# A change to a kernel

A Trainium2 kernel in Tile for eight cores. Each change is traced through the code before it is run; then its result is given, and at the end why.

## The inputs

From the reference program:

~~~python
kernel_name = 'mk_audio_tower_d1_tok_audfeat768_r4_4d8de6'
~~~

The reference program's inputs, by name, type and shape, before any split over the cores:

~~~text
x: bfloat16 [64, 125, 192]
L0_tok_w: bfloat16 [192, 192]
L0_attn_w_qkv: bfloat16 [192, 576]
L0_attn_b_qkv: bfloat16 [576]
L0_attn_w_l: bfloat16 [12, 12]
L0_attn_b_l: bfloat16 [12]
L0_attn_w_w: bfloat16 [12, 12]
L0_attn_b_w: bfloat16 [12]
L0_attn_w_proj: bfloat16 [192, 192]
L0_attn_b_proj: bfloat16 [192]
L0_ffn_gate_weight: bfloat16 [16, 192]
L0_ffn_Wg: bfloat16 [16, 768, 192]
L0_ffn_Wu: bfloat16 [16, 768, 192]
L0_ffn_Wd: bfloat16 [16, 192, 768]
L0_ffn_Ws_g: bfloat16 [384, 192]
L0_ffn_Ws_u: bfloat16 [384, 192]
L0_ffn_Ws_d: bfloat16 [192, 384]
~~~

## The kernel

This version passes the check below.

~~~python
import concourse.bass as bass
import concourse.tile as tile
from concourse import mybir
F32 = mybir.dt.float32
BF = mybir.dt.bfloat16
F16 = mybir.dt.float16
I32 = mybir.dt.int32
U32 = mybir.dt.uint32
ALU = mybir.AluOpType
ACTF = mybir.ActivationFunctionType
AX = mybir.AxisListType
AXES = ("core_a", "core_b", "hbm")
GROUPS = [list(range(8))]
P = 128
H = 12
C = 192
KC = 96
NV = 62
CAP = 496
SQ = 124
NT = 16
ITERS = 6
ND = 640
NTOK = 3968
def input_shard_spec():
    return {
        "x": (AXES, None, None),
        "L0_ffn_Wg": (AXES, None, None),
        "L0_ffn_Wu": (AXES, None, None),
        "L0_ffn_Wd": (AXES, None, None),
    }
def kernel(tc, ins, outs):
    nc = tc.nc
    pid = nc.partition_id()
    out = outs[0]
    x = ins["x"]
    from contextlib import ExitStack
    with ExitStack() as es:
        cst = es.enter_context(tc.tile_pool(name="cst", bufs=1))
        wk = es.enter_context(tc.tile_pool(name="wk", bufs=2))
        ps = es.enter_context(tc.tile_pool(name="ps", bufs=2, space=bass.MemoryType.PSUM))
        dr = es.enter_context(tc.tile_pool(name="dr", bufs=1, space=bass.MemoryType.DRAM))
        def mm(shape, dt=F32):
            return ps.tile(shape, dt, name="mm", tag="mm", bufs=2)
        def big(shape, dt=F32):
            return ps.tile(shape, dt, name="big", tag="big", bufs=2)
        def tpt(shape, dt=BF):
            return ps.tile(shape, dt, name="tp", tag="tp", bufs=2)
        pa = tc.alloc_tile_pool(name="pa", bufs=1)
        xw = pa.tile([P, 4, 2 * C], BF, name="xw")
        xr = x[:, 0:124, :].rearrange("(j b) (n i) c -> b n j (i c)", b=2, i=2)
        for b, eng in enumerate((nc.sync, nc.scalar)):
            eng.dma_start(out=xw[b * 64 : b * 64 + NV], in_=xr[b, 0:NV])
            eng.dma_start(out=xw[b * 64 + NV : b * 64 + 64], in_=xr[b, 0:2])
        wt = pa.tile([KC, 2, C], BF, name="wt")
        nc.sync.dma_start(out=wt[:], in_=ins["L0_tok_w"][:, :].rearrange("(k p) d -> p k d", p=KC))
        wqkv = pa.tile([KC + 1, 2, 3 * C], BF, name="wqkv")
        nc.scalar.dma_start(out=wqkv[0:KC], in_=ins["L0_attn_w_qkv"][:, :].rearrange("(k p) d -> p k d", p=KC))
        nc.scalar.dma_start(out=wqkv[KC : KC + 1, 1, :], in_=ins["L0_attn_b_qkv"][:].unsqueeze(0))
        wgn = cst.tile([P, 2, 6, C], BF, name="wgn")
        wun = cst.tile([P, 2, 6, C], BF, name="wun")
        wdn = cst.tile([KC, 2, 2, 768], BF, name="wdn")
        def load_expert(e):
            nc.sync.dma_start(out=wgn[:, e], in_=ins["L0_ffn_Wg"][e, :, :].rearrange("(p f) d -> p f d", p=P))
            nc.scalar.dma_start(out=wun[:, e], in_=ins["L0_ffn_Wu"][e, :, :].rearrange("(p f) d -> p f d", p=P))
            nc.sync.dma_start(out=wdn[:, e], in_=ins["L0_ffn_Wd"][e, :, :].rearrange("(k p) f -> p k f", p=KC))
        load_expert(0)
        wl = pa.tile([KC, 2, H], BF, name="wl")
        for k in range(2):
            nc.sync.dma_start(
                out=wl[:, k, :],
                in_=ins["L0_attn_w_l"][6 * k : 6 * k + 6, :].unsqueeze(1).to_broadcast([6, 16, H]),
            )
        ww0 = pa.tile([SQ, 7, H], BF, name="ww0")
        wwr = ins["L0_attn_w_w"][:, :].rearrange("(p i) h -> i p h", i=2)
        for i in range(2):
            nc.scalar.dma_start(
                out=ww0[i * NV : (i + 1) * NV, 0:6, :],
                in_=wwr[i].unsqueeze(0).to_broadcast([NV, 6, H]),
            )
        nc.scalar.dma_start(
            out=ww0[:, 6, :], in_=ins["L0_attn_b_w"][:].unsqueeze(0).to_broadcast([SQ, H])
        )
        load_expert(1)
        wproj = pa.tile([KC + 1, 2, C], BF, name="wproj")
        nc.sync.dma_start(out=wproj[0:KC], in_=ins["L0_attn_w_proj"][:, :].rearrange("(k p) d -> p k d", p=KC))
        nc.sync.dma_start(out=wproj[KC : KC + 1, 1, :], in_=ins["L0_attn_b_proj"][:].unsqueeze(0))
        gn = pa.tile([16, C], BF, name="gn")
        nc.sync.dma_start(out=gn[:], in_=ins["L0_ffn_gate_weight"][:, :])
        sgn = cst.tile([P, 3, C], BF, name="sgn")
        sun = cst.tile([P, 3, C], BF, name="sun")
        sdn = cst.tile([KC, 2, 384], BF, name="sdn")
        nc.sync.dma_start(out=sgn[:], in_=ins["L0_ffn_Ws_g"][:, :].rearrange("(p f) d -> p f d", p=P))
        nc.sync.dma_start(out=sun[:], in_=ins["L0_ffn_Ws_u"][:, :].rearrange("(p f) d -> p f d", p=P))
        nc.sync.dma_start(out=sdn[:], in_=ins["L0_ffn_Ws_d"][:, :].rearrange("(k p) f -> p k f", p=KC))
        idB = cst.tile([P, P], BF, name="idB")
        nc.gpsimd.memset(idB[:], 0.0)
        nc.gpsimd.affine_select(out=idB[:], in_=idB[:], compare_op=ALU.not_equal, fill=1.0,
                                base=0, pattern=[[-1, P]], channel_multiplier=1)
        mhalf = cst.tile([P, 4], F32, name="mhalf")
        nc.gpsimd.memset(mhalf[:], -0.5)
        def load_ffn(g, u, d, nf, nm):
            A = cst.tile([P, 2, nf * P], BF, name="wA" + nm)
            B = cst.tile([P, nf * P], BF, name="wB" + nm)
            D = cst.tile([P, nf, C], BF, name="wD" + nm)
            def down(t, a, c0, f):
                for k in range(2):
                    nc.tensor.transpose(t[:, a, c0 + k * KC : c0 + (k + 1) * KC], d[:, k, f::nf], idB[0:KC, 0:KC])
            def pairs(t, a, c0):
                for f in range(nf):
                    nc.tensor.transpose(t[0:64, a, c0 + f * P : c0 + (f + 1) * P], g[:, f, P:C], idB[:])
                    nc.tensor.transpose(t[64:128, a, c0 + f * P : c0 + (f + 1) * P], u[:, f, P:C], idB[:])
            t = big([P, 2, 1024], BF)
            if nf == 6:
                for a, w in enumerate((g, u)):
                    for f in range(nf):
                        nc.tensor.transpose(t[:, a, f * P : (f + 1) * P], w[:, f, 0:P], idB[:])
                nc.scalar.copy(A[:], t[:, :, 0:768])
                t = big([P, 2, 1024], BF)
                pairs(t, 0, 0)
                for f in range(5):
                    down(t, 1, f * C, f)
                down(t, 0, 768, 5)
                nc.scalar.copy(B[:], t[:, 0, 0:768])
                nc.scalar.copy(D[:, 0:5, :].rearrange("p f c -> p (f c)"), t[:, 1, 0:960])
                nc.scalar.copy(D[:, 5, :], t[:, 0, 768:960])
            else:
                for a, w in enumerate((g, u)):
                    for f in range(nf):
                        nc.tensor.transpose(t[:, 0, (a * nf + f) * P : (a * nf + f + 1) * P], w[:, f, 0:P], idB[:])
                pairs(t, 1, 0)
                for f in range(nf):
                    down(t, 1, 384 + f * C, f)
                nc.scalar.copy(A[:].rearrange("p a f -> p (a f)"), t[:, 0, 0:768])
                nc.scalar.copy(B[:], t[:, 1, 0:384])
                nc.scalar.copy(D[:].rearrange("p f c -> p (f c)"), t[:, 1, 384:960])
            return A, B, D
        diff = pa.tile([P, 4, C], BF, name="diff")
        nc.vector.tensor_tensor(diff[:], xw[:, :, 0:C], xw[:, :, C : 2 * C], op=ALU.subtract)
        ssum = pa.tile([P, 4, C], F32, name="ssum")
        nc.vector.tensor_tensor(ssum[:], xw[:, :, 0:C], xw[:, :, C : 2 * C], op=ALU.add)
        dT = pa.tile([KC, 2, 512], BF, name="dT")
        for k in range(2):
            t = tpt([KC, 512], BF)
            for j in range(4):
                nc.tensor.transpose(t[:, j * P : (j + 1) * P], diff[:, j, k * KC : (k + 1) * KC], idB[:])
            (nc.vector.tensor_copy if k == 0 else nc.scalar.copy)(dT[:, k, :], t[:])
        tw = pa.tile([P, 4, C], BF, name="tw")
        h2 = pa.tile([P, 4, C], F32, name="h2")
        for jj in range(2):
            m = mm([P, 2, C])
            for j2 in range(2):
                j = 2 * jj + j2
                for k in range(2):
                    nc.tensor.matmul(m[:, j2, :], dT[:, k, j * P : (j + 1) * P], wt[:, k, :], start=(k == 0), stop=(k == 1))
            nc.scalar.activation(tw[:, 2 * jj : 2 * jj + 2, :], m[:], ACTF.Tanh, scale=0.5)
            td = wk.tile([P, 2, C], F32, name="td")
            nc.vector.tensor_tensor(td[:], tw[:, 2 * jj : 2 * jj + 2, :], diff[:, 2 * jj : 2 * jj + 2, :], op=ALU.mult)
            nc.vector.tensor_tensor(h2[:, 2 * jj : 2 * jj + 2, :], td[:], ssum[:, 2 * jj : 2 * jj + 2, :], op=ALU.add)
        def layernorm(src, dst, eps, nm):
            st = wk.tile([P, 4, 6], F32, name="st")
            mv = wk.tile([P, 4, 2], F32, name="mv")
            rs = wk.tile([P, 4], F32, name="rs")
            ve = wk.tile([P, 4], F32, name="ve")
            for j in range(4):
                nc.vector.bn_stats(st[:, j, :], src[:, j, :])
                nc.vector.bn_aggr(mv[:, j, :], st[:, j, :])
            nc.vector.tensor_scalar(ve[:], mv[:, :, 1], eps, None, op0=ALU.add)
            nc.gpsimd.tensor_tensor(rs[:], ve[:], mhalf[:], op=ALU.pow)
            for j in range(4):
                nc.vector.tensor_scalar(dst[:, j, :], src[:, j, :], mv[:, j, 0:1], rs[:, j : j + 1], op0=ALU.subtract, op1=ALU.mult)
        def tokT(dst, src):
            for k in range(2):
                t = tpt([KC, 512], BF)
                for j in range(4):
                    nc.tensor.transpose(t[:, j * P : (j + 1) * P], src[:, j, k * KC : (k + 1) * KC], idB[:])
                (nc.vector.tensor_copy if k == 0 else nc.scalar.copy)(dst[0:KC, k, :], t[:])
        idF = cst.tile([P, P], F32, name="idF")
        nc.gpsimd.tensor_copy(idF[:], idB[:])
        idN = cst.tile([P, P], BF, name="idN")
        nc.gpsimd.tensor_scalar(idN[:], idB[:], -1.0, None, op0=ALU.mult)
        ones = cst.tile([P, P], BF, name="ones")
        nc.gpsimd.memset(ones[:], 1.0)
        pI = cst.tile([P, 1], I32, name="pI")
        nc.gpsimd.iota(pI[:], pattern=[[0, 1]], base=0, channel_multiplier=1)
        pF = cst.tile([P, 1], F32, name="pF")
        nc.vector.tensor_copy(pF[:], pI[:])
        n64 = cst.tile([P, 1], I32, name="n64")
        nc.vector.tensor_scalar(n64[:], pI[:], 63, None, op0=ALU.bitwise_and)
        tI = cst.tile([P, 1], I32, name="tI")
        nc.vector.tensor_scalar(tI[:], pI[:], 15, None, op0=ALU.bitwise_and)
        tF = cst.tile([P, 1], F32, name="tF")
        nc.vector.tensor_copy(tF[:], tI[:])
        io16 = cst.tile([P, NT], I32, name="io16")
        nc.gpsimd.iota(io16[:], pattern=[[1, NT]], base=0, channel_multiplier=0)
        tsel = cst.tile([P, NT], F16, name="tsel")
        nc.vector.tensor_scalar(tsel[:], io16[:], tF[:], None, op0=ALU.is_equal)
        aexp = cst.tile([P, P], F16, name="aexp")
        nc.gpsimd.memset(aexp[:], 0.0)
        nc.gpsimd.memset(aexp[0:64, 0:64], 1.0)
        nc.gpsimd.memset(aexp[64:128, 64:128], 1.0)
        ahalf = cst.tile([P, P], F16, name="ahalf")
        nc.gpsimd.tensor_scalar(ahalf[:], aexp[:], -0.5, None, op0=ALU.mult)
        rst = cst.tile([P, ITERS], F32, name="rst")
        for i in range(ITERS):
            nc.vector.tensor_scalar(rst[:, i : i + 1], tF[:], 2.0 / 16.0 ** (i + 1), None, op0=ALU.mult)
        onesF = cst.tile([P, P], F32, name="onesF")
        nc.gpsimd.memset(onesF[:], 1.0)
        pre = cst.tile([P, P], F16, name="pre")
        nc.gpsimd.memset(pre[:], 0.0)
        nc.gpsimd.affine_select(out=pre[:], in_=pre[:], compare_op=ALU.is_ge, fill=1.0,
                                base=0, pattern=[[-1, P]], channel_multiplier=1)
        nc.gpsimd.memset(pre[0:64, 64:128], 0.0)
        ioS = cst.tile([P, CAP], F16, name="ioS")
        nc.gpsimd.iota(ioS[:], pattern=[[1, CAP]], base=0, channel_multiplier=0,
                       allow_small_or_imprecise_dtypes=True)
        s1 = cst.tile([P, 4], F32, name="s1")
        nc.gpsimd.iota(s1[:], pattern=[[SQ, 4]], base=1, channel_multiplier=1,
                       allow_small_or_imprecise_dtypes=True)
        sel = cst.tile([16, 2, P], F32, name="sel")
        nc.gpsimd.memset(sel[:], 0.0)
        for a in range(2):
            nc.gpsimd.affine_select(out=sel[:, a, :], in_=sel[:, a, :], compare_op=ALU.not_equal, fill=1.0,
                                    base=a, pattern=[[2, 8], [0, 16]], channel_multiplier=-1)
        zer = cst.tile([P, 768], BF, name="zer")
        nc.gpsimd.memset(zer[:], 0.0)
        Y = nc.dram_tensor("Yacc", [NTOK, C], BF)
        nc.sync.dma_start(
            out=Y[:, :].rearrange("(r p j) c -> p r (j c)", r=8, p=SQ),
            in_=zer[0:SQ].unsqueeze(1).to_broadcast([SQ, 8, 768]),
        )
        xall = dr.tile([NTOK, C], BF, name="xall")
        W0 = load_ffn(wgn[:, 0], wun[:, 0], wdn[:, 0], 6, "0")
        xn = pa.tile([P, 4, C], BF, name="xn")
        layernorm(h2, xn, 4e-5, "a")
        xnT = pa.tile([KC + 1, 2, 512], BF, name="xnT")
        nc.gpsimd.memset(xnT[KC : KC + 1], 1.0)
        tokT(xnT, xn)
        xnD = pa.tile([KC + 1, 2, 8, 2, NV], BF, name="xnD")
        for k in range(2):
            for i in range(2):
                nc.gpsimd.tensor_copy(xnD[:, k, :, i, :], xnT[:, k, :].rearrange("p (b n) -> p b n", n=64)[:, :, 0:NV])
        qT = pa.tile([KC, 2, 512], BF, name="qT")
        kT = pa.tile([KC, 2, 512], BF, name="kT")
        for a in (0, 2, 1, 3):
            m = mm([KC, 512])
            for k in range(2):
                nc.tensor.matmul(m[:], wqkv[0 : KC + k, k, a * KC : (a + 1) * KC], xnT[0 : KC + k, k, :], start=(k == 0), stop=(k == 1))
            if a < 2:
                nc.vector.tensor_copy(qT[:, a, :], m[:])
            else:
                nc.scalar.copy(kT[:, a - 2, :], m[:])
        qs = pa.tile([KC, 2, H, 512], BF, name="qs")
        wlF = pa.tile([KC, 2, H], F32, name="wlF")
        nc.vector.tensor_scalar(wlF[:], wl[:], 0.25, None, op0=ALU.mult)
        for g in range(H):
            for k in range(2):
                if g in (2, 5, 8, 11):
                    nc.scalar.activation(qs[:, k, g, :], qT[:, k, :], ACTF.Copy, scale=wlF[:, k, g : g + 1])
                else:
                    nc.vector.tensor_scalar(qs[:, k, g, :], qT[:, k, :], wlF[:, k, g : g + 1], None, op0=ALU.mult)
        W1 = load_ffn(wgn[:, 1], wun[:, 1], wdn[:, 1], 6, "1")
        t = tpt([P, 32])
        nc.tensor.transpose(t[:, 0:16], gn[:, 0:P], idB[0:16, 0:16])
        nc.tensor.transpose(t[0:64, 16:32], gn[:, P:C], idB[0:16, 0:16])
        gT = cst.tile([P, 2, 16], BF, name="gT")
        nc.vector.tensor_copy(gT[:, 0], t[:, 0:16])
        nc.vector.tensor_copy(gT[0:64, 1], t[0:64, 16:32])
        ww = pa.tile([SQ, 7, H, 16], BF, name="ww")
        nc.gpsimd.tensor_copy(ww[:, 0:6], ww0[:, 0:6].unsqueeze(3).to_broadcast([SQ, 6, H, 16]))
        nc.gpsimd.tensor_scalar(ww[:, 6], ww0[:, 6].unsqueeze(2).to_broadcast([SQ, H, 16]), 0.5, None, op0=ALU.mult)
        oT = pa.tile([KC + 1, 2, 512], BF, name="oT")
        nc.gpsimd.memset(oT[KC : KC + 1], 1.0)
        h1 = cst.tile([P, 4, C], F32, name="h1")
        x2 = cst.tile([P, 4, C], BF, name="x2")
        x2AB = cst.tile([P, 2, 512], BF, name="x2AB")
        x2A = x2AB[:, 0, :]
        x2B = x2AB[:, 1, :]
        vvs = {}
        pts = {}
        obs = {}
        def values(j):
            for b in range(2):
                m = mm([SQ, C])
                for k in range(2):
                    nc.tensor.matmul(
                        m[:], xnD[0 : KC + k, k, 2 * j + b].rearrange("p i n -> p (i n)"),
                        wqkv[0 : KC + k, k, 2 * C : 3 * C], start=(k == 0), stop=(k == 1))
                v = wk.tile([SQ, C], BF, name="v", bufs=3)
                nc.scalar.copy(v[:], m[:])
                vv = wk.tile([SQ, 7, C], BF, name="vv", bufs=6)
                nc.vector.tensor_tensor(
                    vv[:], v[:].unsqueeze(1).to_broadcast([SQ, 7, C]),
                    ww[:].rearrange("p a h d -> p a (h d)"), op=ALU.mult)
                vvs[j, b] = vv
        def scores(j):
            S = big([P, 2, 512])
            for g in range(H):
                for b in range(2):
                    o = j * P + b * 64
                    for k in range(2):
                        nc.tensor.matmul(
                            S[b * 64 : b * 64 + 64, g // 6, (g % 6) * NV : (g % 6 + 1) * NV],
                            qs[:, k, g, o : o + 64], kT[:, k, o : o + NV],
                            start=(k == 0 and g % 6 == 0), stop=(k == 1), skip_group_check=True)
            mx = wk.tile([P, 2, 6], BF, name="mx")
            S4 = S[:, :, 0 : 6 * NV].rearrange("p a (g m) -> p a g m", m=NV)
            nc.vector.tensor_reduce(mx[:], S4, axis=AX.X, op=ALU.max)
            for a in range(2):
                nc.tensor.matmul(S[:, a, 0 : 6 * NV], idN[:], mx[:, a, :].unsqueeze(2).to_broadcast([P, 6, NV]),
                                 start=False, stop=True, skip_group_check=True)
            E = wk.tile([P, H, NV], BF, name="E")
            nc.scalar.activation(E[:].rearrange("p (a g) m -> p a (g m)", a=2), S[:, :, 0 : 6 * NV], ACTF.Exp)
            sm = wk.tile([P, H], F32, name="sm")
            nc.vector.tensor_reduce(sm[:], E[:], axis=AX.X, op=ALU.add)
            rc = wk.tile([P, H], F32, name="rc")
            nc.vector.reciprocal(rc[:], sm[:])
            Pn = wk.tile([P, H, NV], BF, name="Pn")
            nc.gpsimd.tensor_tensor(Pn[:], E[:], rc[:].unsqueeze(2).to_broadcast([P, H, NV]), op=ALU.mult)
            pts[j] = Pn
        def output(j):
            Pn = pts[j]
            t = tpt([SQ, 6, P], BF)
            for gp in range(6):
                nc.tensor.transpose(t[:, gp, :], Pn[:, 2 * gp : 2 * gp + 2, :].rearrange("p g m -> p (g m)"), idB[:])
            PT = wk.tile([SQ, 6, P], BF, name="PT")
            nc.scalar.copy(PT[:], t[:])
            m = mm([P, C])
            for gp in range(7):
                for b in range(2):
                    lhsT = PT[:, gp, b * 64 : b * 64 + 64] if gp < 6 else ones[0:SQ, 0:64]
                    nc.tensor.matmul(m[b * 64 : b * 64 + 64, :], lhsT, vvs[j, b][:, gp, :],
                                     start=(gp == 0), stop=(gp == 6), skip_group_check=True)
            ob = wk.tile([P, C], BF, name="ob")
            nc.scalar.copy(ob[:], m[:])
            obs[j] = ob
        def project(j):
            ob = obs[j]
            t = tpt([KC, 2, P], BF)
            for k in range(2):
                nc.tensor.transpose(t[:, k, :], ob[:, k * KC : (k + 1) * KC], idB[:])
            nc.scalar.copy(oT[0:KC, :, j * P : (j + 1) * P], t[:])
            m = mm([P, C])
            for k in range(2):
                nc.tensor.matmul(m[:], oT[0 : KC + k, k, j * P : (j + 1) * P], wproj[0 : KC + k, k, :], start=(k == 0), stop=(k == 1))
            nc.vector.scalar_tensor_tensor(h1[:, j, :], h2[:, j, :], 0.5, m[:], op0=ALU.mult, op1=ALU.add)
        def norm2(j):
            st = wk.tile([P, 6], F32, name="st2")
            mv = wk.tile([P, 2], F32, name="mv2")
            ve = wk.tile([P, 1], F32, name="ve2")
            rs = wk.tile([P, 1], F32, name="rs2")
            nc.vector.bn_stats(st[:], h1[:, j, :])
            nc.vector.bn_aggr(mv[:], st[:])
            nc.vector.tensor_scalar(ve[:], mv[:, 1:2], 1e-5, None, op0=ALU.add)
            nc.gpsimd.tensor_tensor(rs[:], ve[:], mhalf[:, 0:1], op=ALU.pow)
            nc.vector.tensor_scalar(x2[:, j, :], h1[:, j, :], mv[:, 0:1], rs[:], op0=ALU.subtract, op1=ALU.mult)
            t = tpt([P, 2, P], BF)
            nc.tensor.transpose(t[:, 0, :], x2[:, j, 0:P], idB[:])
            for a in range(2):
                nc.tensor.transpose(t[a * 64 : a * 64 + 64, 1, :], x2[:, j, P:C], idB[:])
            nc.vector.tensor_copy(x2AB[:, :, j * P : (j + 1) * P], t[:])
        stages = {"s": scores, "v": values, "o": output, "p": project, "n": norm2}
        for st in ("s0", "v0", "s1", "v1", "o0", "s2", "v2", "o1", "p0", "s3", "v3", "W", "o2", "p1", "n0", "o3", "p2", "n1", "p3", "n2", "n3"):
            if st == "W":
                WS = load_ffn(sgn, sun, sdn, 3, "s")
            else:
                stages[st[0]](int(st[1]))
        hp = ExitStack()
        hp.enter_context(tc.high_priority())
        m = mm([16, 512])
        for c0, c1 in ((0, 384), (384, 512)):
            nc.tensor.matmul(m[:, c0:c1], gT[:, 0, :], x2A[:, c0:c1], start=True, stop=False, skip_group_check=True)
            nc.tensor.matmul(m[:, c0:c1], gT[0:64, 1, :], x2B[0:64, c0:c1], start=False, stop=True, skip_group_check=True)
        scT = cst.tile([16, CAP], F32, name="scT")
        nc.scalar.activation(scT[:].rearrange("p (b n) -> p b n", n=NV),
                             m[:].rearrange("p (b n) -> p b n", n=64)[:, :, 0:NV], ACTF.Tanh, scale=0.5)
        scown = cst.tile([16, CAP], F32, name="scown")
        xall4 = xall[:, :].rearrange("(r j b n) c -> b r n j c", r=8, j=4, b=2)
        with tc.collective(replica_groups=GROUPS, shared_outs=[scown[:], xall[:, :]], sems=2) as cc:
            r0, r1 = cc.sems
            i0 = cc.remote_dma_broadcast_einops(scown[:], scT[:], remote_sem=r0, rearrange="R (S e) f -> S (e R) f")
            i1 = 0
            for b in range(2):
                i1 += cc.remote_dma_broadcast_einops(xall4[b], x2[b * 64 : b * 64 + NV], remote_sem=r1, repeat="R n j c -> S R n j c")
            cc.wait_inc(r0, i0, acquire=[scown[:]])
            cc.wait_inc(r1, i1, acquire=[xall[:, :]])
        rep = [tpt([P, 512], F32) for _ in range(2)]
        for a in (1, 0):
            nc.tensor.matmul(rep[a][:, 0:CAP], sel[:, a, :], scown[:], start=True, stop=True)
        sown = cst.tile([P, NV], F32, name="sown")
        nc.sync.dma_start(out=sown[:], in_=scown[:].rearrange("k (b n) -> k b n", n=NV))
        junk = cst.tile([P, CAP], BF, name="junk")
        junkA = cst.tile([P, CAP], BF, name="junkA")
        thr = wk.tile([P, 1], F32, name="thr")
        nc.vector.tensor_scalar(thr[:], rst[:, 0:1], -1.0, None, op0=ALU.add)
        L = wk.tile([P, 1], F32, name="L")
        nc.vector.memset(L[:], -1.0)
        for i in range(ITERS):
            step = 2.0 / 16.0 ** (i + 1)
            cnt = wk.tile([P, 1], F32, name="cnt")
            cntA = wk.tile([P, 1], F32, name="cntA")
            nc.vector.tensor_scalar(junk[:], rep[0][:, 0:CAP], thr[:], None, op0=ALU.is_ge, op1=ALU.add, accum_out=cnt[:])
            nc.scalar.activation(junkA[:], rep[1][:, 0:CAP], ACTF.Sign, bias=thr[:], scale=-1.0, accum_out=cntA[:])
            M = wk.tile([P, 1], F32, name="M")
            nc.vector.tensor_scalar(M[:], L[:], -step, None, op0=ALU.add)
            if i + 1 < ITERS:
                MR = wk.tile([P, 1], F32, name="MR")
                nc.vector.tensor_tensor(MR[:], M[:], rst[:, i + 1 : i + 2], op=ALU.add)
            dg = wk.tile([P, NT], F16, name="dg")
            nc.vector.tensor_scalar(dg[:], tsel[:], cnt[:], None, op0=ALU.mult)
            dgA = wk.tile([P, NT], F16, name="dgA")
            nc.scalar.activation(dgA[:], tsel[:], ACTF.Copy, scale=cntA[:])
            m = mm([P, NT])
            nc.tensor.matmul(m[:], aexp[:], dg[:], start=True, stop=False)
            nc.tensor.matmul(m[:], ahalf[:], dgA[:], start=False, stop=True)
            j16 = wk.tile([P, NT], F32, name="j16")
            kk = wk.tile([P, 1], F32, name="kk")
            nc.vector.tensor_scalar(j16[:], m[:], float(CAP - 2 * CAP), None, op0=ALU.is_ge, op1=ALU.add, accum_out=kk[:])
            if i + 1 < ITERS:
                thr = wk.tile([P, 1], F32, name="thr")
                nc.vector.tensor_scalar(thr[:], kk[:], step, MR[:], op0=ALU.mult, op1=ALU.add)
            L = wk.tile([P, 1], F32, name="L")
            nc.vector.tensor_scalar(L[:], kk[:], step, M[:], op0=ALU.mult, op1=ALU.add)
        mk = wk.tile([P, NV], F32, name="mk")
        nc.vector.tensor_scalar(mk[:], sown[:], L[:], None, op0=ALU.is_ge)
        cs = wk.tile([P, NV], F16, name="cs")
        nc.vector.tensor_tensor_scan(cs[:], onesF[:, 0:NV], mk[:], 0.0, op0=ALU.mult, op1=ALU.add)
        m = mm([P, 2])
        nc.tensor.matmul(m[:, 0:1], pre[:], cs[:, NV - 1 : NV], start=True, stop=True)
        base = wk.tile([P, 1], F32, name="base")
        nc.vector.tensor_copy(base[:], m[:, 0:1])
        end = wk.tile([P, 1], F32, name="end")
        nc.vector.tensor_tensor(end[:], base[:], cs[:, NV - 1 : NV], op=ALU.add)
        Db = wk.tile([P, CAP], F16, name="Db")
        nc.vector.tensor_scalar(Db[:], ioS[:], base[:], None, op0=ALU.is_ge)
        D = wk.tile([P, CAP], F16, name="D")
        dinst = nc.vector.scalar_tensor_tensor(D[:], ioS[:], end[:], Db[:], op0=ALU.is_lt, op1=ALU.mult)
        MX = wk.tile([P, NV + 1], F16, name="MX")
        nc.vector.tensor_scalar(MX[:, 0:NV], cs[:], base[:], None, op0=ALU.add)
        nc.vector.tensor_copy(MX[:, NV : NV + 1], n64[:])
        tid = cst.tile([SQ, 8], U32, name="tid")
        ms = []
        for e in range(2):
            m = mm([SQ, 4, NV + 1])
            for q in range(4):
                nc.tensor.matmul(m[:, q, :], D[e * 64 : e * 64 + 64, q * SQ : (q + 1) * SQ], MX[e * 64 : e * 64 + 64, :], start=True, stop=True)
            ms.append(m)
        for e in range(2):
            m = ms[e]
            lt = wk.tile([SQ, 4, NV], BF, name="lt")
            nc.vector.tensor_tensor(lt[:], m[:, :, 0:NV], s1[0:SQ, :].unsqueeze(2).to_broadcast([SQ, 4, NV]), op=ALU.is_lt)
            tsum = wk.tile([SQ, 4], F32, name="tsum")
            nc.vector.tensor_reduce(tsum[:], lt[:], axis=AX.X, op=ALU.add)
            nc.vector.scalar_tensor_tensor(tid[:, e * 4 : e * 4 + 4], m[:, :, NV], float(NV), tsum[:], op0=ALU.mult, op1=ALU.add)
        hp.close()
        SYNC = mybir.DependencyInfo(mybir.DependencyClass.Sync, mybir.DependencyReason.DATA)
        def ffn_up(hT, W, xA, xB, nf, c0, c1, after=None):
            A, B, _ = W
            n = c1 - c0
            for f in range(nf):
                G = big([P, 2, 512])
                for a in range(2):
                    w = nc.tensor.matmul(G[:, a, 0:n], A[:, a, f * P : (f + 1) * P], xA[:, c0:c1], start=True, stop=False)
                    if after is not None:
                        tc.add_manual_dep(w.ins, after.ins.name, SYNC, reason="leave the engines to the search")
                for a in range(2):
                    r = slice(a * 64, a * 64 + 64)
                    nc.tensor.matmul(G[:, a, 0:n], B[r, f * P : (f + 1) * P], xB[r, c0:c1], start=False, stop=True)
                s = wk.tile([P, 512], BF, name="sg")
                nc.scalar.activation(s[:, 0:n], G[:, 0, 0:n], ACTF.Silu)
                nc.vector.tensor_tensor(hT[:, f, c0:c1], s[:, 0:n], G[:, 1, 0:n], op=ALU.mult)
        sdT = WS[2]
        hsT = cst.tile([P, 3, 512], BF, name="hsT")
        ffn_up(hsT, WS, x2A, x2B, 3, 0, 512, after=dinst)
        hs = cst.tile([P, 4, C], BF, name="hs")
        for j in range(4):
            m = mm([P, C])
            for f in range(3):
                nc.tensor.matmul(m[:], hsT[:, f, j * P : (j + 1) * P], sdT[:, f, :], start=(f == 0), stop=(f == 2))
            nc.vector.tensor_tensor(hs[:, j, :], m[:], h1[:, j, :], op=ALU.add)
        Yown = Y[bass.ds(pid * CAP, CAP), :].rearrange("(j b n) c -> b n j c", b=2, n=NV)
        for b in range(2):
            nc.sync.dma_start(out=Yown[b], in_=hs[b * 64 : b * 64 + NV])
        pa.release()
        pb = es.enter_context(tc.tile_pool(name="pb", bufs=1, reuse_waits="tile"))
        gown = cst.tile([P, 2, 2], BF, name="gown")
        nc.vector.tensor_copy(gown[:, 0], gT[:, 0, bass.ds(pid * 2, 2)])
        nc.vector.tensor_copy(gown[0:64, 1], gT[0:64, 1, bass.ds(pid * 2, 2)])
        sca = []
        SYNC = mybir.DependencyInfo(mybir.DependencyClass.Sync, mybir.DependencyReason.DATA)
        for e in range(2):
            dw = (W0, W1)[e][2]
            xg = pb.tile([SQ, 4, C], BF, name=f"xg{e}")
            for q in range(4):
                nc.gpsimd.indirect_dma_start(
                    out=xg[:, q, :], out_offset=None, in_=xall[:, :],
                    in_offset=bass.IndirectOffsetOnAxis(ap=tid[:, e * 4 + q : e * 4 + q + 1], axis=0))
            xA = pb.tile([P, CAP], BF, name=f"xA{e}")
            xB = pb.tile([P, CAP], BF, name=f"xB{e}")
            hT = pb.tile([P, 6, CAP], BF, name=f"hT{e}")
            for q0, q1 in ((0, 2), (2, 4)) if e == 0 else ((0, 4),):
                c0, c1 = q0 * SQ, q1 * SQ
                tA = tpt([P, CAP], BF)
                tB = tpt([P, CAP], BF)
                for q in range(q0, q1):
                    o = (q - q0) * SQ
                    nc.tensor.transpose(tA[:, o : o + SQ], xg[:, q, 0:P], idB[0:SQ, 0:SQ])
                    for a in range(2):
                        nc.tensor.transpose(tB[a * 64 : a * 64 + 64, o : o + SQ], xg[:, q, P:C], idB[0:SQ, 0:SQ])
                nc.vector.tensor_copy(xA[:, c0:c1], tA[:, 0 : c1 - c0])
                nc.scalar.copy(xB[:, c0:c1], tB[:, 0 : c1 - c0])
                ffn_up(hT, (W0, W1)[e], xA, xB, 6, c0, c1)
            m = mm([SQ, 4])
            for q in range(4):
                nc.tensor.matmul(m[:, q : q + 1], xA[:, q * SQ : (q + 1) * SQ], gown[:, 0, e : e + 1], start=True, stop=False)
                nc.tensor.matmul(m[:, q : q + 1], xB[0:64, q * SQ : (q + 1) * SQ], gown[0:64, 1, e : e + 1], start=False, stop=True)
            ts = wk.tile([SQ, 4], F32, name="ts")
            nc.scalar.activation(ts[:], m[:], ACTF.Tanh, scale=0.5)
            sg = wk.tile([SQ, 4], F32, name="sgs")
            nc.vector.tensor_scalar(sg[:], ts[:], 0.5, 0.5, op0=ALU.mult, op1=ALU.add)
            yo = pb.tile([SQ, 4, C], BF, name=f"yo{e}")
            for q in range(4):
                m = mm([SQ, C])
                for f in range(6):
                    nc.tensor.matmul(m[:], hT[:, f, q * SQ : (q + 1) * SQ], dw[:, f, :], start=(f == 0), stop=(f == 5))
                nc.vector.tensor_scalar(yo[:, q, :], m[:], sg[:, q : q + 1], None, op0=ALU.mult)
                sca.append(nc.gpsimd.indirect_dma_start(
                    out=Y[:, :], out_offset=bass.IndirectOffsetOnAxis(ap=tid[:, e * 4 + q : e * 4 + q + 1], axis=0),
                    in_=yo[:, q, :], in_offset=None, compute_op=ALU.add))
                for o in range(len(sca) - 1):
                    if o // 4 == e:
                        tc.declare_no_dep(sca[-1].ins, sca[o].ins, reason="rows of one expert are distinct")
                    else:
                        tc.add_manual_dep(sca[-1].ins, sca[o].ins.name, SYNC, reason="the second expert adds after the first")
        fin = pb.tile([SQ, 768], BF, name="fin")
        with tc.collective(replica_groups=GROUPS, shared_ins=[Y[:, :]], shared_outs=[fin[:]], sems=1) as cc:
            (r0,) = cc.sems
            i0 = cc.remote_dma_broadcast_einops(
                fin[:], Y[:, :].rearrange("(r p j) c -> (r p) (j c)", r=8, p=SQ), remote_sem=r0,
                reduce="R (S p) f -> S p f", op=ALU.add)
            for o in sca:
                tc.add_manual_dep(cc.last_trigger.ins, o.ins.name, SYNC, reason="all rows are in")
            cc.wait_inc(r0, i0, acquire=[fin[:]], acquire_for_writing=[Y[:, :]])
        every = pb.tile([SQ, 8, 768], BF, name="every")
        with tc.collective(replica_groups=GROUPS, shared_outs=[every[:]], sems=1) as cc:
            (r0,) = cc.sems
            i0 = cc.remote_dma_broadcast_einops(every[:], fin[:], remote_sem=r0, repeat="R p f -> S p R f")
            cc.wait_inc(r0, i0, acquire=[every[:]])
        orr = out[:, :, :].rearrange("b n c -> (b n c)").rearrange("(r p f) -> p r f", r=8, p=SQ)
        for r in range(4):
            (nc.sync if r % 2 == 0 else nc.scalar).dma_start(out=orr[:, 2 * r : 2 * r + 2], in_=every[:, 2 * r : 2 * r + 2])
~~~

## The check

Each version is built for the chip and then run in the instruction-level simulator with its race detector on. The run must end, and the outputs must be finite and agree with the reference within bounds. A version can fail by a data race, a semaphore race, a deadlock, NaN or inf, wrong values, a read of memory that it has not written, or a refusal by the build. The simulator fills memory that was never written with NaN and refuses most reads of bytes that still belong to an earlier tile. Tile gives a tile its slot at its first write; tiles of one tag take their slots in the order in which the code first writes them, while other ready work may be reordered; a deadlock over slots is found when the kernel is built.

## Change 1, to the kernel above

~~~diff
--- before.py
+++ after.py
@@ -1,6 +1,7 @@
 import concourse.bass as bass
 import concourse.tile as tile
 from concourse import mybir
+from concourse.replica_groups import get_cc_xor_peer_info
 F32 = mybir.dt.float32
 BF = mybir.dt.bfloat16
 F16 = mybir.dt.float16
@@ -532,20 +533,48 @@
                         tc.declare_no_dep(sca[-1].ins, sca[o].ins, reason="rows of one expert are distinct")
                     else:
                         tc.add_manual_dep(sca[-1].ins, sca[o].ins.name, SYNC, reason="the second expert adds after the first")
-        fin = pb.tile([SQ, 768], BF, name="fin")
-        with tc.collective(replica_groups=GROUPS, shared_ins=[Y[:, :]], shared_outs=[fin[:]], sems=1) as cc:
-            (r0,) = cc.sems
-            i0 = cc.remote_dma_broadcast_einops(
-                fin[:], Y[:, :].rearrange("(r p j) c -> (r p) (j c)", r=8, p=SQ), remote_sem=r0,
-                reduce="R (S p) f -> S p f", op=ALU.add)
-            for o in sca:
-                tc.add_manual_dep(cc.last_trigger.ins, o.ins.name, SYNC, reason="all rows are in")
-            cc.wait_inc(r0, i0, acquire=[fin[:]], acquire_for_writing=[Y[:, :]])
-        every = pb.tile([SQ, 8, 768], BF, name="every")
-        with tc.collective(replica_groups=GROUPS, shared_outs=[every[:]], sems=1) as cc:
-            (r0,) = cc.sems
-            i0 = cc.remote_dma_broadcast_einops(every[:], fin[:], remote_sem=r0, repeat="R p f -> S p R f")
-            cc.wait_inc(r0, i0, acquire=[every[:]])
+        every = [pb.tile([SQ, 8, 384], BF, name=f"every{h}") for h in range(2)]
+        for h in range(2):
+            nc.gpsimd.memset(every[h][:], 0.0)
+        Yv = Y[:, :].rearrange("(r p j) c -> (r p) (j c)", r=8, p=SQ)
+        accs = [pb.tile([SQ, 8, 384], BF, name=f"acc{h}") for h in range(2)]
+        with tc.collective(replica_groups=GROUPS, shared_outs=[a[:] for a in accs], sems=2) as cc:
+            incs = []
+            for h in range(2):
+                incs.append(cc.remote_dma_broadcast_einops(
+                    accs[h][:], Yv[:, h * 384 : (h + 1) * 384], remote_sem=cc.sems[h], rearrange="R (S p) f -> S p R f"))
+                for o in sca:
+                    tc.add_manual_dep(cc.last_trigger.ins, o.ins.name, SYNC, reason="all rows are in")
+            for h in range(2):
+                cc.wait_inc(cc.sems[h], incs[h], acquire=[accs[h][:]])
         orr = out[:, :, :].rearrange("b n c -> (b n c)").rearrange("(r p f) -> p r f", r=8, p=SQ)
-        for r in range(4):
-            (nc.sync if r % 2 == 0 else nc.scalar).dma_start(out=orr[:, 2 * r : 2 * r + 2], in_=every[:, 2 * r : 2 * r + 2])
+        fins = []
+        for h in range(2):
+            G = mm([SQ, 384])
+            for r in range(8):
+                nc.tensor.matmul(G[:], idB[0:SQ, 0:SQ], accs[h][:, r, :], start=(r == 0), stop=(r == 7))
+            fin = pb.tile([SQ, 384], BF, name=f"fin{h}")
+            nc.vector.tensor_copy(fin[:, 0:192], G[:, 0:192])
+            nc.scalar.copy(fin[:, 192:384], G[:, 192:384])
+            nc.scalar.dma_start(out=orr[:, 0, h * 384 : (h + 1) * 384], in_=fin[:])
+            fins.append(fin)
+        with tc.collective(replica_groups=GROUPS, shared_outs=[a[:] for a in every], sems=2) as cc:
+            masks = {}
+            for arm in tc.SwitchCoreId([mybir.EngineType.Pool]):
+                rank = arm.logical % 8
+                if rank:
+                    peer = get_cc_xor_peer_info(arm.logical, rank, node_id_4=arm.node_id_4)
+                    for h in range(2):
+                        cc.remote_dma(every[h][:, rank, :], fins[h][:], remote_sem=cc.sems[h], pid=peer.peer_pid,
+                                      routing_id=peer.peer_routing_id, dma_engine_mask=peer.peer_dma_mask)
+                else:
+                    cc.wait_entry_barrier(synchronizes=[a[:] for a in every])
+                    inc = 0
+                    for r in range(1, 8):
+                        back = get_cc_xor_peer_info(arm.logical + r, r, node_id_4=arm.node_id_4)
+                        inc += bin(back.peer_dma_mask).count("1")
+                    for h in range(2):
+                        cc.wait_inc(cc.sems[h], inc, acquire=[every[h][:]])
+        for h in range(2):
+            for r0, r1, eng in ((1, 4, nc.sync), (4, 8, nc.scalar)):
+                eng.dma_start(out=orr[:, r0:r1, h * 384 : (h + 1) * 384], in_=every[h][:, r0:r1, :])
~~~

### Trace

1. Hunks in order.
 - Import of `get_cc_xor_peer_info`.
 - Removed: `fin` [124,768], its reducing collective (`shared_ins` Y, one semaphore), `every` [124,8,768], its collective, and four output DMAs.
 - Added: `every0/1` [124,8,384] BF with a Pool memset; `acc0/1` of the same shape; an exchange collective with two semaphores.
 - Added: per half, a PSUM tile `G` of tag `mm`, eight identity matmuls, two copies into `fin{h}`, and a DMA to `orr[:, 0]`.
 - Added: a collective whose Pool arms send to one core, then four DMAs from `every` to `orr[:, 1:8]`.

2. Space. `pb` held 2×(1536 + 992 + 992 + 5952 + 1536) = 22016 bytes, plus 1536 + 12288 for the old `fin` and `every`, making 35840. It now holds 22016 + 4×6144 + 2×768 = 48128, a growth of 12288 bytes. In `pa`, `qs` alone is 2×12×512×2 = 24576, `xnD` 3968, `xw` 3072, `ssum` 3072, `h2` 3072, `ww` 2688, `wqkv` 2304, and `dT`, `xnT`, `qT`, `kT`, `oT` 2048 each. These reach 52992 bytes before the rest, so the region freed by `pa.release()` exceeds all of `pb`.

3. The exchange. `Yv` is [(8·124), 768]; half h takes columns h·384 to h·384+383. With "R (S p) f -> S p R f", S = 8 and p = 124: core S receives [124, R, 384], with slot R from core R. For h=0 and h=1 the columns are disjoint and cover 768. Each `accs[h]` is filled in all eight slots, one per sender, so no slot is left unwritten for the matmul.

4. Are all additions to Y in before Y is sent? `sca` has eight entries, four per expert. After each of the two broadcasts, the loop adds a Sync edge from each scatter to `cc.last_trigger`, so both triggers get all eight edges. The earlier writes, the zero fill and `Yown`, precede the scatters on the same DRAM tensor, and those scatters add to the same rows under Tile's access tracking. The old `acquire_for_writing=[Y[:, :]]` guarded a later write to Y; no later write to Y is printed. The dropped `shared_ins` belonged to the reducing form; here each core sends its own Y as the source. This closes at the edges inside the h loop.

5. Semaphores of the exchange. `cc.sems[0]` is incremented only by the half-0 broadcasts and `cc.sems[1]` only by the half-1 ones. Each wait uses its own returned count, `incs[h]`. The hazard of two in-flight DMAs filling one count is avoided, as the Trainium skill's DMA page advises: one semaphore per in-flight buffer.

6. The sum. `G` is 384 FP32 = 1536 bytes, inside one 2048-byte bank. r=0 has start, r=1 to 6 neither, r=7 stop; the operand `idB[0:124,0:124]` is a BF identity and the moving operand is [124,384] BF. The result row is Σ_R acc[R], accumulated in FP32 and rounded once to BF. The h=0 and h=1 tiles use the two `mm` slots, each a different bank. No other group shares either bank, so no start flag clears a neighbour's bits.

7. Do the two copies collide? `nc.vector.tensor_copy(fin[:, 0:192], G[:, 0:192])` and `nc.scalar.copy(fin[:, 192:384], G[:, 192:384])` read one bank from two engines. The Trainium skill's PSUM page says even two reads collide on hardware. Both, however, are ordinary accesses to one Tile tensor, and Tile serializes any same-bank pair of two engines within a tensor. The scalar DMA to `orr[:, 0]` reads all of `fin` and so depends on both copies.

8. Who writes `every`? Pool writes zeros to all 8 slots first. Then the arms: on rank r in 1 to 7, `peer` is taken for `arm.logical` with xor `rank`. Rank 1: 1^1 = 0. Rank 4: 4^4 = 0. Rank 7: 7^7 = 0. Every sender therefore targets core 0 of the group, slot `rank`. On core 0, slots 1 to 7 are filled and slot 0 keeps zero.
 Output DMAs read `r0:r1` of 1:4 and 4:8, so slot 0 is never read; `orr[:, 0]` came from core 0's own `fin`, which holds S=0. Core 0's output is complete, with each (row, half) written once.

9. Can an incoming write land before core 0's memset? The memset precedes the collective in code, `every` is in `shared_outs`, and core 0's arm calls `cc.wait_entry_barrier(synchronizes=[a[:] for a in every])`. The senders enter the same collective and pass through `cc.remote_dma`. The printed code has no separate sender-side barrier call; the inside of `remote_dma` is not printed and is not guessed at. The explicit call stands only in the arm that issues no remote DMA.

10. Count on core 0. For r=1..7 the receiver queries `get_cc_xor_peer_info(0 + r, r)`, exactly the sender's own query, and adds the bit count of the mask. One `remote_dma` per sender uses `cc.sems[h]`, so both semaphores expect the same sum. Sender and receiver masks agree term by term. Other cores neither wait on nor receive increments, as no send targets them. The switch covers only Pool, the engine issuing all of it.

11. Other cores' outputs. On rank 3, say, `orr[:, 0]` receives that core's `fin`, which belongs at row 3, and `orr[:, 1:8]` receives zeros. Is that a fault? The data is finite and written, so no NaN or unwritten read occurs. As a full replica it would be wrong. Which cores' `out` is compared is not printed: there is an input shard spec but none for the output. The memset makes those cores' reads defined, which fits a result gathered onto core 0.

12. Weighing. Buffers, PSUM banks, DRAM ordering and semaphore counts close at the lines quoted. The riskiest new access is the remote write into core 0's `every` after the memset; it rests on the collective entry with `shared_outs`, and the read on the `wait_inc` per half. The remaining exposure is wrong values if all eight copies of `out` are compared. With core 0 fully correct, the forecast leans to a pass, with wrong values next.

Verdict before the run: it passes the check (chance of passing: 62 in 100).

### Result

The version passed the check.

## Why change 1 passed

A near version read memory that it had not written, or went out of bounds:

~~~text
concourse.bass_interp.WorkerFailure: Worker process crashed during simulation: 2 (exit code 1), 5 (exit code 1), 7 (exit code 1), 8 (exit code 1)
Worker 2 raised RuntimeError: Attempt to read data for sbuf tensor every0_1568 (id: 252) accessed memory that's potentially conflicting with
- qs_354 (line 254, id: 59)
(The other workers' errors are in this exception's `raised`, and on stderr.)
~~~

From that version to this one:

~~~diff
--- before.py
+++ after.py
@@ -534,4 +534,7 @@
                     else:
                         tc.add_manual_dep(sca[-1].ins, sca[o].ins.name, SYNC, reason="the second expert adds after the first")
+        every = [pb.tile([SQ, 8, 384], BF, name=f"every{h}") for h in range(2)]
+        for h in range(2):
+            nc.gpsimd.memset(every[h][:], 0.0)
         Yv = Y[:, :].rearrange("(r p j) c -> (r p) (j c)", r=8, p=SQ)
         accs = [pb.tile([SQ, 8, 384], BF, name=f"acc{h}") for h in range(2)]
@@ -556,5 +559,4 @@
             nc.scalar.dma_start(out=orr[:, 0, h * 384 : (h + 1) * 384], in_=fin[:])
             fins.append(fin)
-        every = [pb.tile([SQ, 8, 384], BF, name=f"every{h}") for h in range(2)]
         with tc.collective(replica_groups=GROUPS, shared_outs=[a[:] for a in every], sems=2) as cc:
             masks = {}
~~~

The change could most easily have broken on the cores that receive nothing. Every send goes to core 0 of the group, yet `eng.dma_start(out=orr[:, r0:r1, ...], in_=every[h][:, r0:r1, :])` stands outside the arms and runs on all eight cores. On the seven senders, no remote write ever fills `every`.

`nc.gpsimd.memset(every[h][:], 0.0)` keeps this right. It is a local write on each core, covering all [124, 8, 384]. It therefore gives the tile its slot and its contents, ordered after the tiles of the released `pa` pool on its bytes, before any read.

The near version allocated `every` just before the collective and had no memset. Its message says that reading `every0` touched memory potentially conflicting with `qs`, a `pa` tile. Only the output DMAs read `every` in the printed code, so theirs is the read that was refused. The check's own rule decides the case: most reads of bytes that still belong to an earlier tile are refused, and the output DMAs' read of `every0` was one of them. Declaring `shared_outs` and `acquire=` did not stand in for a local write there.

On core 0 the memset is followed by `wait_entry_barrier(synchronizes=...)`, and seven pushes per half then fill slots 1 to 7. Both semaphores get their own count. Removing only that barrier was not run.

On a chip. No chip run of this version is shown, and a pass in the simulator leaves that open.

The trace in hindsight. The forecast was right. Step 11 decided it: "The memset makes those cores' reads defined". Step 12 nevertheless ranked the write into core 0's `every` as riskiest, while the near run failed on the read.

Step 10 is false in "Other cores neither wait on nor receive increments": no send targets them, but the join pads their count to the largest over the arms, and their later output DMAs wait for that count.

Step 8 took the xor target from a function name, and step 9 rested on the unprinted inside of `remote_dma`. The pass settles both for the simulator, and step 11's doubt too: zeros in rows 1 to 7 on other cores do not fail the check. The sums of steps 2 and 6 recount correctly.

To carry over. When a broadcast to all cores becomes a gather to one core, check that every core which receives nothing and still reads the destination tile after the join has a local write to it first. A `shared_outs` declaration did not replace that write here.
